# Narrow causal score blocks of two head pairs share a PSUM bank in the exp and row-max stages

A Trainium2 kernel in raw Bass, reviewed for correctness before it was run.

## The reference

~~~python
import numpy as np
import jax
import jax.numpy as jnp
def _softmax(x, axis=-1):
    return jax.nn.softmax(x, axis=axis)
def _gelu(x):
    return jax.nn.gelu(x, approximate=True)
def _silu(x):
    return jax.nn.silu(x)
def _sigmoid(x):
    return jax.nn.sigmoid(x)
def _layernorm(x, axis=-1, eps=1e-05):
    m = jnp.mean(x, axis=axis, keepdims=True)
    v = jnp.var(x, axis=axis, keepdims=True)
    return (x - m) / jnp.sqrt(v + eps)
def _scatter_add(tgt, idx, src, axis=0):
    return tgt.at[idx].add(src)
def _segment_sum(src, seg, n):
    return jax.ops.segment_sum(src, seg, n)
kernel_name = 'mk_seq_postln_d1_jaxref_r4_1cc643'
def setup_inputs(seed: int=0):
    np.random.seed(seed)
    _w = jnp.asarray
    def _L0_attn_setup():
        import jax, jax.numpy as jnp
        import numpy as np
        B, T, C = (4, 512, 256)
        H = 16
        D = C // H
        key = jax.random.key(seed)
        k1, k2, k3, k4, k5 = jax.random.split(key, 5)
        s = 0.02
        return {'x': jax.random.normal(k1, (B, T, C), dtype=jnp.float32), 'Wqkv': jax.random.normal(k2, (C, 3 * C), dtype=jnp.float32) * s, 'bqkv': jnp.zeros((3 * C,), dtype=jnp.float32), 'Wout': jax.random.normal(k3, (C, C), dtype=jnp.float32) * s, 'bout': jnp.zeros((C,), dtype=jnp.float32)}
    _L0_attn_in = _L0_attn_setup()
    def _L0_ffn_setup():
        import jax, jax.numpy as jnp
        import numpy as np
        D_IN, D_HID = (256, 1024)
        def _ternary(key, shape):
            return jax.random.randint(key, shape, -1, 2).astype(jnp.float32)
        def _tlin(x, w, s):
            return jnp.einsum('bsi,oi->bso', x, w) * s
        key = jax.random.key(seed)
        ks = jax.random.split(key, 12)
        inv = lambda fan: 1.0 / np.sqrt(fan).astype(np.float32)
        return {'x': jax.random.normal(ks[0], (4, 512, D_IN), dtype=jnp.float32), 'w1_w': _ternary(ks[1], (D_HID, D_IN)), 'w1_s': jax.random.uniform(ks[2], (D_HID,), dtype=jnp.float32) * inv(D_IN), 'w2_w': _ternary(ks[3], (D_HID, D_IN)), 'w2_s': jax.random.uniform(ks[4], (D_HID,), dtype=jnp.float32) * inv(D_IN), 'h1_w': _ternary(ks[5], (D_HID, D_HID)), 'h1_s': jax.random.uniform(ks[6], (D_HID,), dtype=jnp.float32) * inv(D_HID), 'h2_w': _ternary(ks[7], (D_HID, D_HID)), 'h2_s': jax.random.uniform(ks[8], (D_HID,), dtype=jnp.float32) * inv(D_HID), 'w3_w': _ternary(ks[9], (D_IN, D_HID)), 'w3_s': jax.random.uniform(ks[10], (D_IN,), dtype=jnp.float32) * inv(D_HID)}
    _L0_ffn_in = _L0_ffn_setup()
    _d = {'L0_attn_x': _L0_attn_in['x'], 'L0_attn_Wqkv': _L0_attn_in['Wqkv'], 'L0_attn_bqkv': _L0_attn_in['bqkv'], 'L0_attn_Wout': _L0_attn_in['Wout'], 'L0_attn_bout': _L0_attn_in['bout'], 'L0_ffn_w1_w': _L0_ffn_in['w1_w'], 'L0_ffn_w1_s': _L0_ffn_in['w1_s'], 'L0_ffn_w2_w': _L0_ffn_in['w2_w'], 'L0_ffn_w2_s': _L0_ffn_in['w2_s'], 'L0_ffn_h1_w': _L0_ffn_in['h1_w'], 'L0_ffn_h1_s': _L0_ffn_in['h1_s'], 'L0_ffn_h2_w': _L0_ffn_in['h2_w'], 'L0_ffn_h2_s': _L0_ffn_in['h2_s'], 'L0_ffn_w3_w': _L0_ffn_in['w3_w'], 'L0_ffn_w3_s': _L0_ffn_in['w3_s']}
    _x0 = _d['L0_attn_x']
    _d['L0_attn_x'] = jax.random.normal(jax.random.fold_in(jax.random.key(seed), 1), (16, 512, 256), dtype=_x0.dtype)
    del _x0
    return _d
def reference(L0_attn_x, L0_attn_Wqkv, L0_attn_bqkv, L0_attn_Wout, L0_attn_bout, L0_ffn_w1_w, L0_ffn_w1_s, L0_ffn_w2_w, L0_ffn_w2_s, L0_ffn_h1_w, L0_ffn_h1_s, L0_ffn_h2_w, L0_ffn_h2_s, L0_ffn_w3_w, L0_ffn_w3_s):
    def _L0_attn_ref(x, Wqkv, bqkv, Wout, bout):
        import jax, jax.numpy as jnp
        import numpy as np
        B, T, C = (4, 512, 256)
        H = 16
        D = C // H
        b, t, c = x.shape
        scale = D ** (-0.5)
        qkv = x @ Wqkv + bqkv
        qkv = qkv.reshape(b, t, 3, H, D)
        q = qkv[:, :, 0].transpose(0, 2, 1, 3)
        k = qkv[:, :, 1].transpose(0, 2, 1, 3)
        v = qkv[:, :, 2].transpose(0, 2, 1, 3)
        att = jnp.einsum('bhqd,bhkd->bhqk', q, k) * scale
        causal = jnp.tril(jnp.ones((t, t), dtype=bool))
        att = jnp.where(causal, att, -jnp.inf)
        att = jax.nn.softmax(att, axis=-1)
        y = jnp.einsum('bhqk,bhkd->bhqd', att, v)
        y = y.transpose(0, 2, 1, 3).reshape(b, t, c)
        return y @ Wout + bout
    def _L0_ffn_ref(x, w1_w, w1_s, w2_w, w2_s, h1_w, h1_s, h2_w, h2_s, w3_w, w3_s):
        import jax, jax.numpy as jnp
        import numpy as np
        D_IN, D_HID = (256, 1024)
        def _ternary(key, shape):
            return jax.random.randint(key, shape, -1, 2).astype(jnp.float32)
        def _tlin(x, w, s):
            return jnp.einsum('bsi,oi->bso', x, w) * s
        h = jax.nn.silu(_tlin(x, w1_w, w1_s)) * _tlin(x, w2_w, w2_s)
        h = jax.nn.gelu(_tlin(h, h1_w, h1_s), approximate=False)
        h = jax.nn.gelu(_tlin(h, h2_w, h2_s), approximate=False)
        return _tlin(h, w3_w, w3_s)
    x = L0_attn_x
    x = _layernorm(x + _L0_attn_ref(x, L0_attn_Wqkv, L0_attn_bqkv, L0_attn_Wout, L0_attn_bout), axis=-1)
    x = _layernorm(x + _L0_ffn_ref(x, L0_ffn_w1_w, L0_ffn_w1_s, L0_ffn_w2_w, L0_ffn_w2_s, L0_ffn_h1_w, L0_ffn_h1_s, L0_ffn_h2_w, L0_ffn_h2_s, L0_ffn_w3_w, L0_ffn_w3_s), axis=-1)
    return x
_drawn_inputs = setup_inputs
def setup_inputs(seed=0):
    import zlib
    import numpy as np
    out = dict(_drawn_inputs(seed))
    spreads = {'L0_attn_bqkv': (0.0, 0.1), 'L0_attn_bout': (0.0, 0.1)}
    factors = {'L0_attn_Wqkv': 4.786,
     'L0_ffn_w1_w': 8.0,
     'L0_ffn_w1_s': 8.0,
     'L0_ffn_w2_w': 8.0,
     'L0_ffn_w2_s': 8.0,
     'L0_ffn_h1_w': 8.0,
     'L0_ffn_h1_s': 8.0,
     'L0_ffn_h2_w': 8.0,
     'L0_ffn_h2_s': 8.0,
     'L0_ffn_w3_w': 8.0,
     'L0_ffn_w3_s': 8.0}
    for name, (base, spread) in spreads.items():
        noise = np.random.default_rng([zlib.crc32(name.encode()), seed]).standard_normal(out[name].shape)
        drawn = base * np.exp(spread * noise) if base else spread * noise
        out[name] = jnp.asarray(drawn.astype(out[name].dtype))
    for name, factor in factors.items():
        out[name] = (out[name] * factor).astype(out[name].dtype)
    return out
~~~

## The kernel before

This version passed the check below.

Parts that the change does not touch are left out, as marked.

~~~python
from contextlib import ExitStack
import numpy as np
import concourse.bass as bass
from concourse import mybir
F32 = mybir.dt.float32
F32R = mybir.dt.float32r
BF16 = mybir.dt.bfloat16
I32 = mybir.dt.int32
ACT = mybir.ActivationFunctionType
ALU = mybir.AluOpType
AX_X = mybir.AxisListType.X
P = 128
B, T, C = 16, 512, 256
H = 16
D = C // H
HID = 1024
SCALE = float(D) ** -0.5
EPS = 1e-5
NEG = -3.0e38
PIECE = 2048
LOW_BITS = 0xFFF
CB = C // P
KB = HID // P
TB = T // P
HALF = T // 2
G = 4
NG = H // G
PAIRS = G // 2
PARTS = 4
SROWS = PARTS * D
NM_ROWS = 2 * G
VW = D + 1
NP_BUF = 4
MISC = 3
def plan_iteration():
    steps = []
    def add(kind, off, *args):
        steps.append((kind, off, args))
    def exps(g, between):
        e = 0
        for kt in range(TB):
            for p in range(PAIRS):
                add("exp", 0, g, kt, p)
                steps.extend(between.get(e, []))
                e += 1
            if kt:
                add("pv", 0, g, kt - 1)
    def last_pv(g):
        add("pv", 0, g, TB - 1)
        add("o_out", 0, g)
        add("stack", 0 if g + 2 < NG else 1, (g + 2) % NG)
    def hidden(layer, off, half, g, early, after):
        if not early:
            last_pv(g)
            steps.extend(after.get(-1, []))
        for j in range(early, KB):
            add(layer, off, half, j)
            waiting = [(layer, half, k) for k in range(early)] if j == early else []
            for k, unit in enumerate(waiting):
                steps.append(("h_act", off, unit))
                if k == 0:
# ... lines 62 to 68 left out
    def maxes(off, g):
        return [("max", off, (g, t, p)) for t in reversed(range(TB)) for p in range(PAIRS)]
    def gated(off, half, at, others):
        between = {e: list(more) for e, more in others.items()}
        for e, n in at:
# ... lines 74 to 116 left out
STEPS = plan_iteration()
BANKED = [s for s in STEPS if s[0] in
# ... lines 119 to 128 left out
BANKS = ring_banks()
def steps_of(i):
    return [s for s in STEPS if i is None or 0 <= i + s[1] < B]
def over(nc, base, name, shape, dt):
    return nc.alloc_sbuf_tensor_at(name, shape, dt, offset=base)
def build(nc, x, xT, w_qk, w_v, w_out, w_ffn, cols_in, b_out, s3, out):
    with ExitStack() as ctx:
        def sb(name, shape, dt=F32):
            return ctx.enter_context(nc.sbuf_tensor(name, shape, dt))
        def psum(name, shape):
            return ctx.enter_context(nc.psum_tensor(name, shape, F32))
        def sem(name):
            return ctx.enter_context(nc.semaphore(name))
        def dram(name, shape):
            return nc.dram_tensor(name, shape, F32, kind="Internal").ap()
# ... lines 144 to 148 left out
        FFN = (W1, W2, H1, H2, W3)
# ... lines 150 to 216 left out
        o_out, nm_done, x1_hi, v_copied = map(sem, ("o_out", "nm_done", "x1_hi", "v_copied"))
        qk_lo, m_done, m_split, gated, ffn_full, h_lo = map(sem, ("qk_lo", "m_done", "m_split", "gated", "ffn_full", "h_lo"))
        x1_lo, rc_done, o_norm, ln1, ln2 = map(sem, ("x1_lo", "rc_done", "o_norm", "ln1", "ln2"))
        mask_done, x_lo, xr_ready, ln1_pow, ln2_pow = map(sem, ("mask_done", "x_lo", "xr_ready", "ln1_pow", "ln2_pow"))
        consts, setup_v, setup_t, passed = map(sem, ("consts", "setup_v", "setup_t", "passed"))
        tables = sem("tables")
        LN1, LN2 = 7, 12
        TABLES = sum(kind == "table" for kind, _, _ in STEPS)
        N_PARAMS = 6
        SAVES = 16 * 5
        N_CONSTS = 10
        def need(eng, s, n):
            if not (isinstance(n, int) and n <= 0):
                eng.wait_ge(s, n)
        def held(eng):
            eng.sem_inc(passed, 1)
        def pipeline(eng, body):
            for i in (-1, 0, 1, 2):
                body(i, steps_of(i))
            with nc.Fori(3, B - 1, engines=bass.OrderedEngineSet([eng.engine]), hint_back_edge=True) as i:
                body(i, steps_of(None))
            for i in (B - 1, B, B + 1):
                body(i, steps_of(i))
        def e_of(g, kt, p):
            return (g * TB + kt) * PAIRS + p
        HEADS = NG * TB * G
        def u_of(kind, half, j):
            return (2 * half + (kind == "h2")) * KB + j
        def e_cols(kt):
            return T - kt * P
        def m_cols(t):
            return (t + 1) * P
        block = ctx.enter_context(nc.Block())
        @block.sync
        def _(sp):
            sp.dma_start(Wqk[:], w_qk.rearrange("(c p) g n -> p c g n", p=P)).then_inc(params_in, 16)
            sp.dma_start(cols[:], cols_in).then_inc(params_in, 16)
            sp.dma_start(xTs[:], xT[0].rearrange("(c p) t -> p c t", p=P)).then_inc(xT_in, 16)
            sp.wait_ge(osb_set, 2)
            for g in range(NG):
                sp.dma_start(qk_d[g, :, PARTS - 1], Osb[:]).then_inc(const_rows, 16)
            sp.dma_start(Wv[:], w_v.rearrange("(c p) n -> p c n", p=P)).then_inc(params_in, 16)
            sp.dma_start(Wout[:], w_out.rearrange("(c p) n -> p c n", p=P)).then_inc(params_in, 16)
            sp.dma_start(b_tot[:], b_out.rearrange("(a n) -> a n", a=1).broadcast_to([P, C])).then_inc(params_in, 16)
            sp.dma_start(s3b[:], s3.rearrange("(a n) -> a n", a=1).broadcast_to([P, C])).then_inc(params_in, 16)
            pieces = [(n, k) for n, w in enumerate(FFN) for k in range(0, w.shape[1], PIECE // w.shape[2])]
            weight_moves = [(True, p) for p in pieces] + [(False, p) for p in pieces]
            def move_piece():
                to_scratch, (n, k) = weight_moves.pop(0)
                blocks = PIECE // FFN[n].shape[2]
                rows = slice(k * P, (k + blocks) * P)
                if to_scratch:
                    sp.dma_start(raw[n][rows], w_ffn[n][rows]).then_inc(raw_in, 16)
                else:
                    sp.wait_ge(raw_in, 16 * len(pieces))
                    sp.dma_start(FFN[n][:, k:k + blocks].bitcast(F32),
                                 raw[n][rows].rearrange("(k p) n -> p k n", p=P)).then_inc(weights_in[n], 16)
            def move(i, steps):
                for kind, off, a in steps:
                    b = i + off
                    if kind == "load_xT" and not (isinstance(b, int) and b == 0):
                        sp.wait_ge(qk_ready, b * NG)
                        held(sp)
                        sp.dma_start(xTs[:], xT[bass.ds(b, 1)].rearrange("a (c p) t -> p (a c) t", p=P)).then_inc(xT_in, 16)
                    elif kind == "load_x":
                        need(sp, ln1, b * LN1)
                        held(sp)
                        sp.dma_start(xr[:], x[bass.ds(b, 1)].rearrange("a (t p) c -> p (a t) c", p=P)).then_inc(x_in, 16)
                    elif kind == "qk":
                        g, = a
                        sp.wait_ge(qk_lo, b * NG + g + 1)
                        for part, src, rows in ((0, c_hi, slice(0, P)), (1, c_hi, slice(0, G * D)), (1, c_lo, slice(G * D, P)),
                                                (2, c_lo, slice(0, G * D)), (2, c_hi, slice(G * D, P))):
                            sp.dma_start(qk_d[g, rows, part], src[rows].bitcast(F32)).then_inc(qk_saved, 16)
                    elif kind == "stack":
                        g, = a
                        slot = g % 2
                        sp.wait_ge(qk_saved, (b * NG + g + 1) * SAVES)
                        held(sp)
                        need(sp, e_ready, b * HEADS + (g - 1) * TB * G)
                        if g < 2 and isinstance(b, int) and b == 0:
                            sp.wait_ge(const_rows, 16 * NG)
                        held(sp)
                        for dst, qk in ((Qs, 0), (Ks, 1)):
                            rows = qk_d[g, qk * G * D:(qk + 1) * G * D].rearrange("(p s d) r n -> (s d r) p n", p=PAIRS, s=2)
                            sp.dma_start(dst[:, slot].bitcast(F32), rows).then_inc(stack_in[slot], 16)
                    elif kind == "neg_max":
                        g, = a
                        sp.wait_ge(nm_done, b * NG + g + 1)
                        for j in range(G):
                            at = 64 * (j % 2) + PARTS - 1
                            sp.dma_start(Qs[at:at + PARTS + 1:PARTS, g % 2, j // 2].bitcast(F32),
                                         nm[j:NM_ROWS:G].bitcast(F32)).then_inc(nm_in, 16)
                        for _ in range(min(6, len(weight_moves))):
                            move_piece()
                    elif kind == "o_out":
                        g, = a
                        sp.wait_ge(o_out, b * NG + g + 1)
                        held(sp)
                        if g == 0:
                            need(sp, y_ready, b * 2)
                        held(sp)
                        for j in range(G):
                            at = 64 * (g % 2) + D * j
                            sp.dma_start(Oc[at:at + D, g // 2], Osb[32 * j:32 * j + D]).then_inc(o_moved, 16)
                        sp.dma_start(den_d[g * G:(g + 1) * G], Osb[D:P:32, :]).then_inc(o_moved, 16)
                    elif kind == "den":
# ... lines 324 to 347 left out
        def _(pool):
            eye = probs[:, 0, 1, 0:P]
            nc.gpsimd.memset(eye, 0.0).then_inc(consts, 1)
            nc.gpsimd.memset(mask[:], 0.0).then_inc(consts, 1)
            heads = probs[0:2 * H, 0, 0, 0:C].rearrange("h (e d) -> h e d", d=D)
            nc.gpsimd.memset(probs[0:2 * H, 0, 0, 0:C], 0.0).then_inc(consts, 1)
            nc.gpsimd.memset(minus_half, -0.5).then_inc(consts, 1)
            nc.gpsimd.memset(ones_c, 1.0).then_inc(consts, 1)
            nc.gpsimd.memset(Vo[:], 1.0).then_inc(consts, 1)
            pool.wait_ge(consts, 6)
            nc.gpsimd.affine_select(out=eye, in_=eye, compare_op=ALU.not_equal, fill=1.0, base=0,
                                    pattern=[[-1, P]], channel_multiplier=1).then_inc(consts, 1)
            tri = mask[:, T - P:T]
            nc.gpsimd.affine_select(out=tri, in_=tri, compare_op=ALU.is_ge, fill=NEG, base=0,
                                    pattern=[[-1, P]], channel_multiplier=1).then_inc(consts, 1)
            for n in range(2):
                pool.wait_ge(consts, 8 + n)
                nc.gpsimd.affine_select(out=heads, in_=heads, compare_op=ALU.not_equal, fill=1.0, base=-n * H,
                                        pattern=[[-1, H], [0, D]], channel_multiplier=1).then_inc(consts, 1)
            def work(i, steps):
                for kind, off, a in steps:
                    b = i + off
                    if kind == "exp":
                        g, kt, p = a
                        e = e_of(g, kt, p)
                        pool.wait_ge(exp_done, b * HEADS + 2 * e + 2)
                        held(pool)
                        tri_p = probs[:, e % NP_BUF, :, 0:P]
                        nc.gpsimd.affine_select(out=tri_p, in_=tri_p, compare_op=ALU.is_ge, fill=0.0, base=0,
                                                pattern=[[0, 2], [1, P]], channel_multiplier=-1).then_inc(mask_done, 1)
                    elif kind == "ffn_hi":
                        half, j = a
                        pool.wait_ge(x_hi, b * (2 * KB) + half * KB + j + 1)
                        nc.gpsimd.tensor_tensor(Xlo[:, j], full_g[:, j % 2], Xhi[:, j].bitcast(F32),
                                                ALU.subtract).then_inc(x_lo, 1)
                    elif kind == "load_x":
                        if isinstance(b, int) and b == 0:
                            pool.wait_ge(setup_v, 4)
                        pool.wait_ge(x_in, (b + 1) * 16)
                        for t in range(TB):
                            add_b = nc.gpsimd.tensor_tensor(xr[:, t], xr[:, t], b_tot[:], ALU.add)
                        add_b.then_inc(xr_ready, 1)
                    elif kind == "ln1_stats":
                        pool.wait_ge(ln1, b * LN1 + 6)
                        nc.gpsimd.tensor_tensor(rs1, rs1, minus_half, ALU.pow).then_inc(ln1_pow, 1)
                    elif kind == "ln2":
                        half, = a
                        pool.wait_ge(ln2, b * LN2 + 6 * half + 5)
                        nc.gpsimd.tensor_tensor(rs2, rs2, minus_half[:, 0:2], ALU.pow).then_inc(ln2_pow, 1)
            pipeline(pool, work)
        @block.scalar
        def _(act):
            act.wait_ge(consts, 5)
            def work(i, steps):
                for kind, off, a in steps:
                    b = i + off
                    if kind == "exp":
                        g, kt, p = a
                        e, n = e_of(g, kt, p), e_cols(kt)
                        need(act, pv_done, b * (NG * TB) + g * TB + kt - 1)
                        for s in range(2):
                            act.wait_ge(e_ready, b * HEADS + 2 * e + s + 1)
                            nc.scalar.activation(probs[:, e % NP_BUF, s, 0:n], pS[:, s, 0:n], ACT.Exp,
                                                 scale=SCALE).then_inc(exp_done, 1)
                    elif kind == "neg_max":
                        g, = a
                        act.wait_ge(nt_ready, b * NG + g + 1)
                        need(act, nm_in, (b * NG + g) * 64)
                        nc.scalar.activation(nm[:], ring[0:NM_ROWS, BANKS[kind, off, a]], ACT.Copy).then_inc(nm_done, 1)
                    elif kind == "qk":
                        g, = a
                        act.wait_ge(qk_ready, b * NG + g + 1)
                        need(act, qk_saved, (b * NG + g) * SAVES)
                        nc.scalar.activation(c_hi[:], ring[:, BANKS[kind, off, a]], ACT.Identity,
                                             bias=bqk_c[:, g:g + 1]).then_inc(qk_hi, 1)
                    elif kind == "v":
                        kt, = a
                        act.wait_ge(v_ready, b * TB + kt + 1)
                        need(act, pv_done, b * (NG * TB))
                        if isinstance(b, int) and b == 0:
                            act.wait_ge(consts, N_CONSTS)
                        nc.scalar.activation(
                            Vo[:, kt, :, 0:D], ring[:, BANKS[kind, off, a], 0:C].rearrange("p (h d) -> p h d", d=D),
                            ACT.Copy).then_inc(v_copied, 1)
                    elif kind == "o_out":
                        g, = a
                        act.wait_ge(pv_done, b * (NG * TB) + (g + 1) * TB)
                        need(act, o_moved, (b * NG + g) * 80)
                        if g == 0:
                            need(act, r_ready, b * CB)
                        nc.scalar.activation(Osb[:], pO[:], ACT.Copy).then_inc(o_out, 1)
                    elif kind == "x1_turn":
                        c, = a
                        act.wait_ge(xt_ready, b * CB + c + 1)
                        need(act, gu_ready, b * (2 * KB))
                        nc.scalar.activation(x1Thi[:, c], ring[:, BANKS[kind, off, a]], ACT.Copy).then_inc(x1_hi, 1)
                    elif kind == "gu":
                        half, j = a
                        n = half * KB + j
                        act.wait_ge(gu_ready, b * (2 * KB) + n + 1)
                        need(act, ffn_full, b * (2 * KB) + n - 1)
                        if j == 0:
                            groups = (b + 1) * NG + 2 * half + 1
                            act.wait_ge(o_moved, (min(groups, B * NG) if isinstance(b, int) else groups) * 80)
                        nc.scalar.activation(th[:, j % 2], ring[:, BANKS[kind, off, a], 0:HALF], ACT.Tanh,
                                             scale=s1_c[:, j:j + 1]).then_inc(tanh_done, 1)
                    elif kind == "ffn_hi":
                        half, j = a
                        act.wait_ge(ffn_full, b * (2 * KB) + half * KB + j + 1)
                        need(act, f_ready, b * 2 + half)
                        nc.scalar.activation(Xhi[:, j], full_g[:, j % 2], ACT.Copy).then_inc(x_hi, 1)
                    elif kind == "table":
                        name, n = a
                        need(act, tables, b * TABLES + n)
                        nc.scalar.activation(loaded, ones_c[0:1],
                                             ACT.Exp if name == "Exp" else ACT.Gelu).then_inc(tables, 1)
                    elif kind == "h_act":
                        kind, half, j = a
                        u = u_of(kind, half, j)
                        act.wait_ge(h_ready, b * 32 + u + 1)
                        need(act, h_lo, b * 32 + u - 1)
                        src = ring[:, BANKS[kind, off, (half, j)], 0:HALF]
# ... lines 470 to 473 left out
                        nc.scalar.activation(hi, src, ACT.Gelu, scale=sc)
                        nc.scalar.activation(full_h[:, u % 2], src, ACT.Gelu, scale=sc).then_inc(h_full, 1)
            pipeline(act, work)
        @block.vector
        def _(dve):
# ... lines 479 to 493 left out
            dve.wait_ge(setup_t, 1)
            nc.vector.tensor_tensor(b_tot[:], pM[:, 0, 0:C], b_tot[:], ALU.add).then_inc(setup_v, 1)
            tests = [(n, w, at) for n, w in enumerate(FFN) for at in range(0, w.shape[1] * w.shape[2], PIECE)]
            n_tests = len(tests)
            nc.vector.memset(low[:], 0).then_inc(setup_v, 1)
            def weight_test():
                n, w, at = tests.pop(0)
                dve.wait_ge(weights_in[n], 16 * (w.shape[1] * w.shape[2] // PIECE))
                dve.wait_ge(setup_v, 5 + n_tests - len(tests) - 1)
                words = w[:].bitcast(I32).rearrange("p k n -> p (k n)")[:, at:at + PIECE]
                nc.vector.scalar_tensor_tensor(out=low[:], in0=words, scalar=LOW_BITS, in1=low[:],
                                               op0=ALU.bitwise_and, op1=ALU.bitwise_or).then_inc(setup_v, 1)
            def weight_bits():
                while tests:
                    weight_test()
                dve.wait_ge(setup_v, 5 + n_tests)
                nc.vector.tensor_reduce(lowmax, low[:], AX_X, ALU.max).then_inc(setup_v, 1)
                dve.wait_ge(setup_t, 2)
                nc.vector.tensor_copy(flag, pM[0:1, 0, 0:1]).then_inc(setup_v, 1)
            def work(i, steps):
                for kind, off, a in steps:
                    b = i + off
                    if tests and i == 0 and (kind == "neg_max" and a[0] != 1 or kind == "max" and off == 1):
                        weight_test()
                    if kind == "max":
                        g, t, p = a
                        n = m_cols(t)
                        nth = b * HEADS + (g * TB + TB - 1 - t) * G + 2 * p
                        need(dve, m_split, 2 * (b * NG + g))
                        for s in range(2):
                            dve.wait_ge(m_ready, nth + s + 1)
                            held(dve)
                            nc.vector.tensor_tensor_reduce(
                                pM[:, s, 0:n], pM[:, s, 0:n], mask[:, T - n:T], 1.0, NEG, ALU.add, ALU.max,
                                mx[:, t, 2 * p + s:2 * p + s + 1]).then_inc(m_done, 1)
                    elif kind == "neg_max":
                        g, = a
                        dve.wait_ge(m_done, b * HEADS + (g + 1) * TB * G)
                        need(dve, nt_ready, b * NG + g)
                        top, rest = mhl[:, :, 0:G], mhl[:, :, G:2 * G]
                        nc.vector.tensor_scalar(top, mx[:], -1.0, None, ALU.mult).then_inc(m_split, 1)
                        dve.wait_ge(m_split, 2 * (b * NG + g) + 1)
                        nc.vector.scalar_tensor_tensor(out=rest, in0=mx[:], scalar=-1.0, in1=top.bitcast(F32),
                                                       op0=ALU.mult, op1=ALU.subtract).then_inc(m_split, 1)
                    elif kind == "qk":
                        g, = a
                        dve.wait_ge(qk_hi, b * NG + g + 1)
                        nc.vector.scalar_tensor_tensor(
                            out=c_lo[:], in0=ring[:, BANKS[kind, off, a]], scalar=bqk_c[:, g:g + 1],
                            in1=c_hi[:].bitcast(F32), op0=ALU.add, op1=ALU.subtract).then_inc(qk_lo, 1)
                    elif kind == "x1_turn":
                        c, = a
                        dve.wait_ge(x1_hi, b * CB + c + 1)
# ... lines 547 to 579 left out
                    elif kind == "y":
# ... lines 581 to 584 left out
                        nc.vector.tensor_tensor(rows, ring[:, BANKS[kind, off, a]].rearrange("p (t c) -> p t c", c=C),
                                                rows, ALU.add).then_inc(ln1, 1)
                        dve.wait_ge(ln1, b * LN1 + 2 * half + 1)
                        for t in (2 * half, 2 * half + 1):
# ... lines 589 to 606 left out
                    elif kind == "ffn_out":
# ... lines 608 to 614 left out
                        scaled.then_inc(ln2, 1)
                        dve.wait_ge(ln2, at + 1)
                        nc.vector.tensor_tensor(z[:], z[:], x1[:, 2 * half:2 * half + 2], ALU.add).then_inc(ln2, 1)
                    elif kind == "ln2_stats":
                        half, = a
                        at = b * LN2 + 6 * half
                        dve.wait_ge(ln2, at + 2)
                        for t in range(2):
                            st = nc.vector.bn_stats(st2[:, t], z[:, t])
                        st.then_inc(ln2, 1)
                        dve.wait_ge(ln2, at + 3)
                        held(dve)
                        for t in range(2):
                            mv = nc.vector.bn_aggr(mv2[:, t], st2[:, t])
                        mv.then_inc(ln2, 1)
                        dve.wait_ge(ln2, at + 4)
                        nc.vector.tensor_scalar(rs2, mv2[:, :, 1], EPS, None, ALU.add).then_inc(ln2, 1)
                    elif kind == "ln2":
# ... lines 633 to 647 left out
        def _(pe):
            RELEASE = {
# ... lines 650 to 660 left out
            def iteration(i, steps, taken, general):
                def bank(kind, off, a):
                    n = BANKS[kind, off, a]
                    if n in taken:
                        last, last_off, last_a = taken[n]
                        s, per, nth = RELEASE[last](*last_a)
                        pe.wait_ge(s, (i + last_off) * per + nth)
                    taken[n] = (kind, off, a)
                    return ring[:, n]
                def parts(w, act):
                    return (w.bitcast(F32), act.bitcast(F32)) if general else (w, act)
                for kind, off, a in steps:
                    b = i + off
                    if kind == "exp":
                        g, kt, p = a
                        n, slot = e_cols(kt), g % 2
                        if kt == 0 and p == 0:
                            pe.wait_ge(nm_in, (b * NG + g + 1) * 64)
                        for s in range(2):
                            need(pe, exp_done, b * HEADS + 2 * e_of(g, kt, p) + s - 1)
                            rows = slice(SROWS * s, SROWS * (s + 1))
                            nc.tensor.matmul(pS[:, s, 0:n], Ks[rows, slot, p, kt * P:(kt + 1) * P],
                                             Qs[rows, slot, p, kt * P:T], start=True, stop=True).then_inc(e_ready, 1)
                    elif kind == "max":
                        g, t, p = a
                        n, slot = m_cols(t), g % 2
                        nth = b * HEADS + (g * TB + TB - 1 - t) * G + 2 * p
                        if t == TB - 1 and p == 0:
                            pe.wait_ge(stack_in[slot], (b * 2 + g // 2 + 1) * 32)
                        for s in range(2):
                            need(pe, m_done, nth + s - 1)
                            rows = slice(SROWS * s, SROWS * (s + 1))
                            nc.tensor.matmul(pM[:, s, 0:n], Qs[rows, slot, p, t * P:(t + 1) * P],
                                             Ks[rows, slot, p, 0:n], start=True, stop=True).then_inc(m_ready, 1)
                    elif kind == "neg_max":
                        g, = a
                        pe.wait_ge(m_split, 2 * (b * NG + g + 1))
                        to = bank(kind, off, a)
                        for t in range(TB):
                            mm = nc.tensor.matmul(to[0:NM_ROWS, t * P:(t + 1) * P], mhl[:, t], ident[:],
                                                  start=True, stop=True)
                        mm.then_inc(nt_ready, 1)
                    elif kind == "pv":
                        g, kt = a
                        n = e_cols(kt)
                        if kt == 0:
                            if g == 0:
                                pe.wait_ge(v_copied, (b + 1) * TB)
                            need(pe, o_out, b * NG + g)
                        pe.wait_ge(mask_done, b * (NG * TB * PAIRS) + e_of(g, kt, PAIRS - 1) + 1)
                        for p in range(PAIRS):
                            for s in range(2):
                                j = 2 * p + s
                                mm = nc.tensor.matmul(pO[32 * j:32 * j + VW, kt * P:T], Vo[:, kt, G * g + j],
                                                      probs[:, e_of(g, kt, p) % NP_BUF, s, 0:n],
                                                      start=(kt == 0), stop=(kt == TB - 1))
                        mm.then_inc(pv_done, 1)
                    elif kind == "qk":
                        g, = a
                        pe.wait_ge(xT_in, (b + 1) * 16)
                        to = bank(kind, off, a)
                        for c in range(CB):
                            mm = nc.tensor.matmul(to, Wqk[:, c, g], xTs[:, c], start=(c == 0), stop=(c == CB - 1))
                        mm.then_inc(qk_ready, 1)
                    elif kind == "v":
                        kt, = a
                        to = bank(kind, off, a)
                        for c in range(CB):
                            mm = nc.tensor.matmul(to[:, 0:C], xTs[:, c, kt * P:(kt + 1) * P], Wv[:, c],
                                                  start=(c == 0), stop=(c == CB - 1))
                        mm.then_inc(v_ready, 1)
                    elif kind == "den_turn":
                        pe.wait_ge(rec_in, (b + 1) * 16)
                        for m in range(CB):
                            to = bank(kind, off, (m,))
                            nc.tensor.matmul(to, sel[:, m], rec[:], start=True, stop=True).then_inc(r_ready, 1)
                    elif kind == "y":
                        half, = a
                        pe.wait_ge(o_norm, (b + 1) * CB)
                        to = bank(kind, off, a)
                        for t in range(2):
                            tok = slice((2 * half + t) * P, (2 * half + t + 1) * P)
                            for c in range(CB):
                                mm = nc.tensor.matmul(to[:, t * C:(t + 1) * C], Oc[:, c, tok], Wout[:, c],
                                                      start=(c == 0), stop=(c == CB - 1))
                        mm.then_inc(y_ready, 1)
                    elif kind == "x1_turn":
                        c, = a
                        pe.wait_ge(ln1, (b + 1) * LN1)
                        to = bank(kind, off, a)
                        for t in range(TB):
                            mm = nc.tensor.transpose(to[:, t * P:(t + 1) * P], x1[:, t, c * P:(c + 1) * P], ident[:].bitcast(F32))
                        mm.then_inc(xt_ready, 1)
                    elif kind == "gu":
                        half, j = a
                        pe.wait_ge(x1_lo, (b + 1) * CB)
                        tok = slice(half * HALF, (half + 1) * HALF)
                        to = bank(kind, off, a)
                        for n, W in enumerate((W1, W2)):
                            for c in range(CB):
                                for X in (x1Thi, x1Tlo):
                                    w, x_part = parts(W[:, c, j * P:(j + 1) * P], X[:, c, tok])
                                    mm = nc.tensor.matmul(to[:, n * HALF:(n + 1) * HALF], w, x_part,
                                                          start=(c == 0 and X is x1Thi),
                                                          stop=(c == CB - 1 and X is x1Tlo))
                        mm.then_inc(gu_ready, 1)
                    elif kind in ("h1", "h2"):
                        half, j = a
# ... lines 769 to 771 left out
                        for k in range(KB):
                            if j == 0 and k in (0, KB - 1):
                                pe.wait_ge(s, n - (k == 0))
                            for m, X in enumerate(src):
                                w, x_part = parts(W[:, k, j * P:(j + 1) * P], X[:, k])
                                mm = nc.tensor.matmul(to, w, x_part, start=(k == 0 and m == 0),
                                                      stop=(k == KB - 1 and m == 1))
                        mm.then_inc(h_ready, 1)
                    elif kind == "ffn_out":
                        half, = a
                        to = bank(kind, off, a)
                        for t in range(2):
                            tok = slice(t * P, (t + 1) * P)
                            for k in range(KB):
                                if t == 0 and k in (0, KB - 1):
                                    pe.wait_ge(h_lo, b * 32 + half * 16 + 2 * KB - (k == 0))
                                for m, X in enumerate((Xhi, Xlo)):
                                    w, x_part = parts(W3[:, k], X[:, k, tok])
                                    mm = nc.tensor.matmul(to[:, t * C:(t + 1) * C], x_part, w,
                                                          start=(k == 0 and m == 0), stop=(k == KB - 1 and m == 1))
                        mm.then_inc(f_ready, 1)
                for n, (kind, off, a) in taken.items():
                    taken[n] = (kind, off - 1, a)
            def ffn_iterations(taken, general):
# ... lines 796 to 799 left out
                for i in (B - 1, B, B + 1):
                    iteration(i, steps_of(i), taken, general)
            pe.wait_ge(params_in, 16 * N_PARAMS)
            pe.wait_ge(setup_v, 3)
            for c in range(CB):
                mm = nc.tensor.matmul(pM[:, 0, 0:C], full_g[:, c, 0:P], Wout[:, c], start=(c == 0), stop=(c == CB - 1))
            mm.then_inc(setup_t, 1)
            pe.wait_ge(setup_v, 4)
            taken = {}
            for i in (-1, 0):
                iteration(i, steps_of(i), taken, False)
            chunks = sum(w.shape[1] * w.shape[2] // PIECE for w in FFN)
            pe.wait_ge(setup_v, 5 + chunks + 1)
            nc.tensor.matmul(pM[0:1, 0, 0:1], lowmax, ones_c, start=True, stop=True).then_inc(setup_t, 1)
            pe.wait_ge(setup_v, 5 + chunks + 2)
            has_low_bits = pe.value_load(flag, min_val=0, max_val=1 << 20)
            with pe.If(has_low_bits > 0):
# ... lines 817 to 819 left out
def kernel(**inputs):
# ... lines 821 to 845 left out
    args = {n: nc.dram_tensor(f"in_{n}", v.shape, F32, kind="ExternalInput").ap() for n, v in arrays.items()}
    out = nc.dram_tensor("out_0", (B, T, C), F32, kind="ExternalOutput").ap()
# ... lines 848 to 852 left out
~~~

## The change

In the causal score stages, two of the four block widths (256 and 128 columns) leave at least half of a 512-column PSUM bank empty. The change puts both head pairs of such a block side by side in one bank, in `pS` for the exponentials and in `pM` for the row maxima. One ScalarE instruction then evaluates the exponentials of two pairs, so eight score steps per group become six units. The waits on `e_ready` and `exp_done` are recounted in units, and the TensorE no longer stops between the two pairs of a narrow block.

~~~diff
--- before.py
+++ after.py
@@ -30,8 +30,9 @@
 SROWS = PARTS * D
 NM_ROWS = 2 * G
 VW = D + 1
 NP_BUF = 4
+EXP_UNITS = [0, 2, 4, 5, 6]
 MISC = 3
 def plan_iteration():
     steps = []
     def add(kind, off, *args):
@@ -238,9 +239,14 @@
             for i in (B - 1, B, B + 1):
                 body(i, steps_of(i))
         def e_of(g, kt, p):
             return (g * TB + kt) * PAIRS + p
+        def unit_of(g, kt, p):
+            return g * EXP_UNITS[-1] + EXP_UNITS[kt] + (p if kt < 2 else 0)
+        def pairs_of(block, p):
+            return (p,) if block < 2 else range(PAIRS) if p == 0 else ()
         HEADS = NG * TB * G
+        UNITS = 2 * NG * EXP_UNITS[-1]
         def u_of(kind, half, j):
             return (2 * half + (kind == "h2")) * KB + j
         def e_cols(kt):
             return T - kt * P
@@ -292,9 +298,9 @@
                         g, = a
                         slot = g % 2
                         sp.wait_ge(qk_saved, (b * NG + g + 1) * SAVES)
                         held(sp)
-                        need(sp, e_ready, b * HEADS + (g - 1) * TB * G)
+                        need(sp, e_ready, b * UNITS + (g - 1) * 2 * EXP_UNITS[-1])
                         if g < 2 and isinstance(b, int) and b == 0:
                             sp.wait_ge(const_rows, 16 * NG)
                         held(sp)
                         for dst, qk in ((Qs, 0), (Ks, 1)):
@@ -368,14 +374,15 @@
                 for kind, off, a in steps:
                     b = i + off
                     if kind == "exp":
                         g, kt, p = a
-                        e = e_of(g, kt, p)
-                        pool.wait_ge(exp_done, b * HEADS + 2 * e + 2)
-                        held(pool)
-                        tri_p = probs[:, e % NP_BUF, :, 0:P]
-                        nc.gpsimd.affine_select(out=tri_p, in_=tri_p, compare_op=ALU.is_ge, fill=0.0, base=0,
-                                                pattern=[[0, 2], [1, P]], channel_multiplier=-1).then_inc(mask_done, 1)
+                        if pairs_of(kt, p):
+                            pool.wait_ge(exp_done, b * UNITS + 2 * unit_of(g, kt, p) + 2)
+                            held(pool)
+                        for m in pairs_of(kt, p):
+                            tri_p = probs[:, e_of(g, kt, m) % NP_BUF, :, 0:P]
+                            nc.gpsimd.affine_select(out=tri_p, in_=tri_p, compare_op=ALU.is_ge, fill=0.0, base=0,
+                                                    pattern=[[0, 2], [1, P]], channel_multiplier=-1).then_inc(mask_done, 1)
                     elif kind == "ffn_hi":
                         half, j = a
                         pool.wait_ge(x_hi, b * (2 * KB) + half * KB + j + 1)
                         nc.gpsimd.tensor_tensor(Xlo[:, j], full_g[:, j % 2], Xhi[:, j].bitcast(F32),
@@ -402,14 +409,17 @@
                 for kind, off, a in steps:
                     b = i + off
                     if kind == "exp":
                         g, kt, p = a
-                        e, n = e_of(g, kt, p), e_cols(kt)
-                        need(act, pv_done, b * (NG * TB) + g * TB + kt - 1)
-                        for s in range(2):
-                            act.wait_ge(e_ready, b * HEADS + 2 * e + s + 1)
-                            nc.scalar.activation(probs[:, e % NP_BUF, s, 0:n], pS[:, s, 0:n], ACT.Exp,
-                                                 scale=SCALE).then_inc(exp_done, 1)
+                        n, of = e_cols(kt), pairs_of(kt, p)
+                        if of:
+                            at = e_of(g, kt, of[0]) % NP_BUF
+                            need(act, pv_done, b * (NG * TB) + g * TB + kt - 1)
+                            for s in range(2):
+                                act.wait_ge(e_ready, b * UNITS + 2 * unit_of(g, kt, p) + s + 1)
+                                nc.scalar.activation(probs[:, at:at + len(of), s, 0:n],
+                                                     pS[:, s, 0:n * len(of)].rearrange("k (m n) -> k m n", n=n),
+                                                     ACT.Exp, scale=SCALE).then_inc(exp_done, 1)
                     elif kind == "neg_max":
                         g, = a
                         act.wait_ge(nt_ready, b * NG + g + 1)
                         need(act, nm_in, (b * NG + g) * 64)
@@ -519,14 +529,16 @@
                         g, t, p = a
                         n = m_cols(t)
                         nth = b * HEADS + (g * TB + TB - 1 - t) * G + 2 * p
                         need(dve, m_split, 2 * (b * NG + g))
-                        for s in range(2):
-                            dve.wait_ge(m_ready, nth + s + 1)
-                            held(dve)
-                            nc.vector.tensor_tensor_reduce(
-                                pM[:, s, 0:n], pM[:, s, 0:n], mask[:, T - n:T], 1.0, NEG, ALU.add, ALU.max,
-                                mx[:, t, 2 * p + s:2 * p + s + 1]).then_inc(m_done, 1)
+                        for k, m in enumerate(pairs_of(TB - 1 - t, p)):
+                            for s in range(2):
+                                dve.wait_ge(m_ready, nth + 2 * k + s + 1)
+                                held(dve)
+                                part = pM[:, s, k * n:(k + 1) * n]
+                                nc.vector.tensor_tensor_reduce(
+                                    part, part, mask[:, T - n:T], 1.0, NEG, ALU.add, ALU.max,
+                                    mx[:, t, 2 * m + s:2 * m + s + 1]).then_inc(m_done, 1)
                     elif kind == "neg_max":
                         g, = a
                         dve.wait_ge(m_done, b * HEADS + (g + 1) * TB * G)
                         need(dve, nt_ready, b * NG + g)
@@ -675,24 +687,30 @@
                         g, kt, p = a
                         n, slot = e_cols(kt), g % 2
                         if kt == 0 and p == 0:
                             pe.wait_ge(nm_in, (b * NG + g + 1) * 64)
-                        for s in range(2):
-                            need(pe, exp_done, b * HEADS + 2 * e_of(g, kt, p) + s - 1)
-                            rows = slice(SROWS * s, SROWS * (s + 1))
-                            nc.tensor.matmul(pS[:, s, 0:n], Ks[rows, slot, p, kt * P:(kt + 1) * P],
-                                             Qs[rows, slot, p, kt * P:T], start=True, stop=True).then_inc(e_ready, 1)
+                        for k, m in enumerate(pairs_of(kt, p)):
+                            for s in range(2):
+                                if k == 0:
+                                    need(pe, exp_done, b * UNITS + 2 * unit_of(g, kt, p) + s - 1)
+                                rows = slice(SROWS * s, SROWS * (s + 1))
+                                mm = nc.tensor.matmul(pS[:, s, k * n:(k + 1) * n], Ks[rows, slot, m, kt * P:(kt + 1) * P],
+                                                      Qs[rows, slot, m, kt * P:T], start=True, stop=True)
+                                if m == pairs_of(kt, p)[-1]:
+                                    mm.then_inc(e_ready, 1)
                     elif kind == "max":
                         g, t, p = a
                         n, slot = m_cols(t), g % 2
                         nth = b * HEADS + (g * TB + TB - 1 - t) * G + 2 * p
                         if t == TB - 1 and p == 0:
                             pe.wait_ge(stack_in[slot], (b * 2 + g // 2 + 1) * 32)
-                        for s in range(2):
-                            need(pe, m_done, nth + s - 1)
-                            rows = slice(SROWS * s, SROWS * (s + 1))
-                            nc.tensor.matmul(pM[:, s, 0:n], Qs[rows, slot, p, t * P:(t + 1) * P],
-                                             Ks[rows, slot, p, 0:n], start=True, stop=True).then_inc(m_ready, 1)
+                        for k, m in enumerate(pairs_of(TB - 1 - t, p)):
+                            for s in range(2):
+                                if k == 0:
+                                    need(pe, m_done, nth + s - 1)
+                                rows = slice(SROWS * s, SROWS * (s + 1))
+                                nc.tensor.matmul(pM[:, s, k * n:(k + 1) * n], Qs[rows, slot, m, t * P:(t + 1) * P],
+                                                 Ks[rows, slot, m, 0:n], start=True, stop=True).then_inc(m_ready, 1)
                     elif kind == "neg_max":
                         g, = a
                         pe.wait_ge(m_split, 2 * (b * NG + g + 1))
                         to = bank(kind, off, a)
~~~

## The check

The check is the build for the chip, then a run in the instruction-level simulator with its race detector on. The run must end, and the outputs must be finite and agree with the reference within bounds. The ways it can end:

A. it passes
B. a data race: two accesses to the same memory (SBUF, PSUM or DRAM) that nothing orders, a PSUM bank conflict among them
C. a semaphore race: a wait that different increments can meet, or an increment or clear that is not ordered with a wait and can change what the wait sees
D. deadlock or hang: instructions wait on each other for ever, whether the build finds the cycle, the simulator stops, or the run times out
E. NaN or inf turns up in an output or on the way
F. wrong values: finite, but they differ from the reference by more than the check allows
G. a read of memory that was never written or still holds another tile's data, or an access out of bounds
H. the build refuses the kernel: no space, an operand or instruction that the hardware rules do not allow, or a check of the builder such as low-precision accumulation
I. the chip stops the program with an error

## The review, before the run

**Least trusted: `pM` in the "max" steps.** For t = 1 (n = 256) and t = 0 (n = 128), `pairs_of(TB - 1 - t, 0)` gives both pairs. The PE then issues four matmuls, with `k` outer and `s` inner:

1. k0 s0 writes `pM[:, 0, 0:n]`, and `m_ready` becomes nth+1.
2. k0 s1 writes `pM[:, 1, 0:n]`, nth+2.
3. k1 s0 writes `pM[:, 0, n:2n]`, nth+3.
4. k1 s1 writes `pM[:, 1, n:2n]`, nth+4.

Only k = 0 waits: `if k == 0: need(pe, m_done, nth + s - 1)`. The DVE waits `m_ready, nth + 2 * k + s + 1`, so its first `tensor_tensor_reduce` starts at nth+1. It reads and writes `pM[:, 0, 0:n]` in place.

Nothing orders that instruction against matmul 3, which writes the other columns of the same bank on the same 128 partitions. The same holds for the DVE at nth+2 against matmul 4 in bank 1. With n = 256, the DVE pass takes hundreds of nanoseconds, while matmul 3 sits only one matmul behind the increment that released the DVE. The two will really overlap.

The columns are disjoint, so no byte is shared. The Trainium skill, "PSUM — Partial Sum Buffer", says a TensorE write and a VectorE access to one bank and quadrant at the same time collide even at disjoint columns, and must be guarded by bank. Before the change each bank held one block, and the next write to it waited for `m_done`, so this could not occur. The visible ring users keep the rule: `neg_max`, `y` and `gu` increment only on the last matmul into a bank.

**`pS` in the "exp" steps: safe.** `if m == pairs_of(kt, p)[-1]` puts the increment on the last pair's matmul for each `s`, so ScalarE starts after both halves of bank `s` are written. The next unit waits `exp_done >= b*UNITS + 2u + s - 1`, which is the previous unit's read of that bank.

**Unit counts.** Each group has 2+2+1+1 = 6 units, hence 12 increments of `e_ready` and of `exp_done`. `UNITS` = 48 per batch. The `stack` wait `b * UNITS + (g - 1) * 2 * EXP_UNITS[-1]` covers groups up to g-2. For g = 0 it gives 48b-12, which is the previous batch through group 2. Safe.

**Max counts.** There are still 16 `m_ready` and 16 `m_done` per group, and the DVE order matches the PE order. From t = 1 to t = 0, the s = 0 wait of nth-1 covers index nth-2 (k1 s0), and the s = 1 wait of nth covers nth-1. Reuse between units is safe; only the overlap inside a unit is open.

**`probs` slots.** kt = 2 gives `at` = 0 and kt = 3 gives `at` = 2, so `at:at+2` never wraps. `pv_done` at g*TB+kt-1 covers the pv step of kt-2. Pool still makes one `mask_done` increment per pair, so pv's wait `e_of(g, kt, PAIRS - 1) + 1` holds.

**Shapes.** 2×256 = 512 fits a bank. Output `[P, m, n]` matches the rearranged input. The `v` step already uses a three-dimensional activation with looped waits.

**Written-bits.** Both matmuls of a bank use `start=True, stop=True`. The second clears bits, not data, and nothing accumulates afterwards. `neg_max` already does this with four blocks.

**Row tiles.** In the "exp" and "max" steps bank `s` is only written from rows 64s to 64s+63, so their two row tiles never meet in one bank.

**Deadlock.** Pair 1's work only moves earlier to the p = 0 step, where its inputs are already awaited. Every engine walks the same step list.

**Numerics.** Operands, masks and scale are unchanged.

Chances: A 17%, B 73%, C 2%, D 2%, E 1%, F 2%, G 1%, H 1%, I 1%.

Forecast: B.

## The result

The version failed with a data race.

~~~text
PsumBankConflict: PSUM bank conflict (core 0): DVE READ(pM) and the earlier PE WRITE(pM) both use PSUM bank 2, partitions 0-31, and nothing orders them: the earlier instruction is PE instruction #21 and engine DVE is only synchronized with PE instructions through #19. Two engines may not access one 2048-byte PSUM bank within the same 32-partition quadrant at the same time, reads included and whether or not their bytes overlap (here partitions 0-127 on PE and 0-127 on DVE): the bank is one single-ported RAM per partition and the hardware does not arbitrate. On trn2 the NEFF runs to completion and NRT reports TRAINIUM_NC_ERROR_TYPE_PSUM_COLLISION (NRT_EXEC_COMPLETED_WITH_ERR, code 1004), a colliding read can return corrupted data and a colliding Activation or DVE write is mostly dropped; measured for every pairing of a PE write, an Activation read or write and a DVE read or write in one block, clean across quadrants and across banks. Order the two with a semaphore wait, or put them on different banks. (neuron-cc's scheduler fences such pairs, in a pass concourse does not run; Tile serializes the accesses to each PSUM bank.)
Prior Instruction I-6722 :  PE Matmult out=[dt.float32@pM_set+256:[[1024, 128], [1, 256]]] in=[dt.float32r@Ks_set+512:[[2048, 64], [1, 256]], dt.float32r@Qs_set+640:[[2048, 64], [1, 128]]] start_tensor_calc=True stop_tensor_calc=True tile_size=(64, 128) tile_position=(0, 0)  update:S[m_ready]++1
Current Instruction I-3977 : DVE TENSOR_TENSOR_REDUCE_ADD_MAX out=[dt.float32@pM_set:[[1024, 128], [1, 256]], dt.float32@mx_set+4:[[16, 128], [1, 1]]] in=[dt.float32@pM_set:[[1024, 128], [1, 256]], dt.bfloat16@mask_set+256:[[512, 128], [1, 256]], -300000000000000000000000000000000000000, 1] isa_opcode=174 verify=True op_name=TENSOR_TENSOR_REDUCE_ADD_MAX rd1_en=True subdim=0 shape=CustomDveShape.TTSS imm2=0.0 row=1 perf_max=0 stateful=False 
  F
~~~

## The repair

A later version passed the same check. Against the failing version:

~~~diff
--- before.py
+++ after.py
@@ -526,19 +526,19 @@
                     if tests and i == 0 and (kind == "neg_max" and a[0] != 1 or kind == "max" and off == 1):
                         weight_test()
                     if kind == "max":
                         g, t, p = a
                         n = m_cols(t)
                         nth = b * HEADS + (g * TB + TB - 1 - t) * G + 2 * p
                         need(dve, m_split, 2 * (b * NG + g))
                         for k, m in enumerate(pairs_of(TB - 1 - t, p)):
                             for s in range(2):
-                                dve.wait_ge(m_ready, nth + 2 * k + s + 1)
+                                dve.wait_ge(m_ready, nth + 2 * (len(pairs_of(TB - 1 - t, p)) - 1) + s + 1)
                                 held(dve)
                                 part = pM[:, s, k * n:(k + 1) * n]
                                 nc.vector.tensor_tensor_reduce(
                                     part, part, mask[:, T - n:T], 1.0, NEG, ALU.add, ALU.max,
                                     mx[:, t, 2 * m + s:2 * m + s + 1]).then_inc(m_done, 1)
                     elif kind == "neg_max":
                         g, = a
                         dve.wait_ge(m_done, b * HEADS + (g + 1) * TB * G)
                         need(dve, nt_ready, b * NG + g)
~~~

## Why

**The fault.** The narrow row-max blocks put one head of each of the two pairs into each PSUM bank of `pM`, but the handshake between TensorE and VectorE still counts one matmul at a time. For t = 1, `pairs_of(TB - 1 - t, p)` is `pairs_of(2, 0)`, so both pairs run in the p = 0 step with n = 256. The TensorE issues:

1. k = 0, s = 0 into `pM[:, 0, 0:256]`, `m_ready` nth+1
2. k = 0, s = 1 into `pM[:, 1, 0:256]`, nth+2
3. k = 1, s = 0 into `pM[:, 0, 256:512]`, nth+3
4. k = 1, s = 1 into `pM[:, 1, 256:512]`, nth+4

Each matmul increments `m_ready`, and `if k == 0:` lets matmuls 3 and 4 issue without waiting for `m_done`. On the VectorE, `dve.wait_ge(m_ready, nth + 2 * k + s + 1)` is nth+1 for k = 0, s = 0. The first `tensor_tensor_reduce` is therefore ordered, of these four, behind matmul 1 only, and matmul 3 may still be writing the other half of the same 2 KiB bank.

**The message fits this pair.** The PE output is `pM_set+256`, 256 columns. `Ks_set+512` and `Qs_set+640` give slot 0, pair 1, t = 1. Tile position (0, 0) with 64 rows gives s = 0. That is matmul 3.

The DVE reads `pM_set` from column 0. Its accumulator output `mx_set+4` is head 0 of t = 1, and `mask_set+256` is `mask[:, T - n:T]` for n = 256. That is k = 0, s = 0. "Synchronized through #19" against "#21" is the distance from matmul 1 to matmul 3. The bytes are disjoint; what the two share is bank 2 on all 128 partitions.

**The repair.** One line changes: the wait becomes `nth + 2 * (len(pairs_of(TB - 1 - t, p)) - 1) + s + 1`.

- With two pairs it is nth+3 for s = 0 and nth+4 for s = 1. Those are the last matmuls into bank s, so both reads of a bank start after both writes to it. For k = 1 the value is unchanged.
- With one pair it is nth + s + 1, as before, so the wide blocks t = 3 and t = 2 keep their timing.

This is a cure. The increment sits on the matmul, so the VectorE really waits for the last write into the bank.

In the other direction, nothing had to change. The next unit's k = 0 matmuls wait `m_done` at nth′ + s − 1, where nth′ is the next unit's base. From t = 1 to t = 0 this is nth+3 and nth+4, the last reads of banks 0 and 1 of `pM`. The k = 1 matmuls follow in TensorE order.

The exp side is untouched by the repair and passes with it. There `if m == pairs_of(kt, p)[-1]` already puts one `e_ready` increment per bank on the last writer.

**Not settled.** The checker printed one pair. By the same arithmetic the s = 1 read against matmul 4, and the t = 0 block, were also unordered, but no run shows them separately. The message proves a missing order; it does not measure how long the two instructions overlapped. What the later start costs the VectorE is not shown. Moving the `m_ready` increment to the last matmul per bank, with the counts redone, would be another way (not run).

## On a chip

Yes, it can do harm: the tool message says the program runs to completion and reports status 1004, that a colliding read can return corrupted data and that a colliding VectorE write is mostly dropped; through a corrupted read a row maximum in `mx` could be wrong. The Trainium skill's "PSUM — Partial Sum Buffer" reports that error as measured for a TensorE write against VectorE accesses, at disjoint columns of one bank too, and wrong reads and mostly dropped writes for collisions in general. No chip run of this kernel is shown.

## The review in hindsight

The review was right, and it named the exact pair in the tool's message: the VectorE's k = 0, s = 0 pass against matmul 3 in the other half of the bank. The deciding step was to list the four matmuls with their `m_ready` values. It then set them beside "its first `tensor_tensor_reduce` starts at nth+1" and asked what orders the rest of the bank, not only the columns being read. Contrasting this with `pS`, where the increment is on the last pair, closed the sister case. The repaired version bears that out, since it passes with the exp code unchanged.

"The two will really overlap" goes further than the code proves. It is an estimate of timing; the missing wait alone was enough for the verdict. The finding that reuse between units was safe also held: the repaired version passes with those waits unchanged.

## What to carry to other kernels

When a change packs two results into one PSUM bank, recount the waits per bank: the reader has to be ordered against every other engine's write into the bank and quadrants it uses (here by waiting for the last one), not just against the write of its own columns. Disjoint columns do not help, because two engines may not use one bank and quadrant at the same time. Check every stage that received the same packing separately; here the exp stage moved its increment to the last writer, while the row-max stage kept one increment per matmul and a wait on its own.
